# Edge loads in smaller ring slots, table zeroing split into throttled pieces, and startup DMA order on the sync queue

A Trainium2 kernel in raw Bass, reviewed for correctness before it was run.

## The reference

~~~python
import numpy as np
import jax
import jax.numpy as jnp
def _softmax(x, axis=-1):
    return jax.nn.softmax(x, axis=axis)
def _gelu(x):
    return jax.nn.gelu(x, approximate=True)
def _silu(x):
    return jax.nn.silu(x)
def _sigmoid(x):
    return jax.nn.sigmoid(x)
def _layernorm(x, axis=-1, eps=1e-05):
    m = jnp.mean(x, axis=axis, keepdims=True)
    v = jnp.var(x, axis=axis, keepdims=True)
    return (x - m) / jnp.sqrt(v + eps)
def _scatter_add(tgt, idx, src, axis=0):
    return tgt.at[idx].add(src)
def _segment_sum(src, seg, n):
    return jax.ops.segment_sum(src, seg, n)
kernel_name = 'mk_gnn_preln_d1_gnn_r8_6732b0'
def setup_inputs(seed: int=0):
    np.random.seed(seed)
    _w = jnp.asarray
    def _rec_inputs():
        import jax
        import jax.numpy as jnp
        _gk = jax.random.key(seed)
        x = -0.0003713 + 1 * jax.random.normal(jax.random.fold_in(_gk, 1), (12500, 256), jnp.float32)
        _s = jax.random.randint(jax.random.fold_in(_gk, 2), (100000,), 0, 12500, jnp.int32)
        _d = jax.random.randint(jax.random.fold_in(_gk, 3), (100000,), 0, 12500, jnp.int32)
        _loop = jnp.arange(12500, dtype=jnp.int32)
        src = jnp.concatenate([_s, _d, _loop])
        dst = jnp.concatenate([_d, _s, _loop])
        _o = jnp.argsort(dst, stable=True)
        src = src[_o]
        dst = dst[_o]
        edge_attr_128 = 9.41057e-06 + 1 * jax.random.normal(jax.random.fold_in(_gk, 11), (212500, 128), jnp.float32)
        node_vec1 = jax.random.uniform(jax.random.fold_in(_gk, 13), (12500, 1), jnp.float32, 0.0, 0.999973)
        node_vec1_n2 = jax.random.uniform(jax.random.fold_in(_gk, 14), (12500, 1), jnp.float32, 0.0, 0.999973)
        return (x, src, dst, edge_attr_128, node_vec1, node_vec1_n2)
    x, src, dst, edge_attr_128, node_vec1, node_vec1_n2 = _rec_inputs()
    def _L0_gnn_setup():
        import jax, jax.numpy as jnp
        import numpy as np
        NUM_NODES = 6250
        NUM_EDGES = 200000
        NODE_DIM = 256
        EDGE_DIM = 128
        MAX_IN_DEGREE = 512
        MAX_OUT_DEGREE = 512
        key = jax.random.key(seed)
        ks = jax.random.split(key, 12)
        x = jax.random.normal(ks[0], (NUM_NODES, NODE_DIM), dtype=jnp.float32)
        edge_index = jax.random.randint(ks[1], (2, NUM_EDGES), 0, NUM_NODES, dtype=jnp.int64 if jax.config.read('jax_enable_x64') else jnp.int32)
        edge_attr = jax.random.normal(ks[2], (NUM_EDGES, EDGE_DIM), dtype=jnp.float32)
        voronoi_values = jax.random.uniform(ks[3], (NUM_NODES, 1), dtype=jnp.float32)
        centralities = jax.random.uniform(ks[4], (NUM_NODES, 1), dtype=jnp.float32)
        z_in = jax.random.normal(ks[5], (MAX_IN_DEGREE, NODE_DIM), dtype=jnp.float32)
        z_out = jax.random.normal(ks[6], (MAX_OUT_DEGREE, NODE_DIM), dtype=jnp.float32)
        W_cent = jax.random.normal(ks[7], (1, NODE_DIM), dtype=jnp.float32) * 0.5
        b_cent = jnp.zeros((NODE_DIM,), dtype=jnp.float32)
        W_vor = jax.random.normal(ks[8], (1, NODE_DIM), dtype=jnp.float32) * 0.5
        b_vor = jnp.zeros((NODE_DIM,), dtype=jnp.float32)
        W_sum = jax.random.normal(ks[9], (EDGE_DIM, NODE_DIM), dtype=jnp.float32) * (1.0 / np.sqrt(EDGE_DIM))
        b_sum = jnp.zeros((NODE_DIM,), dtype=jnp.float32)
        return {'x': x, 'edge_index': edge_index, 'edge_attr': edge_attr, 'voronoi_values': voronoi_values, 'centralities': centralities, 'z_in': z_in, 'z_out': z_out, 'W_cent': W_cent, 'b_cent': b_cent, 'W_vor': W_vor, 'b_vor': b_vor, 'W_sum': W_sum, 'b_sum': b_sum}
    _L0_gnn_all = _L0_gnn_setup()
    _L0_gnn_in = {k: v for k, v in _L0_gnn_all.items() if k in ('z_in', 'z_out', 'W_cent', 'b_cent', 'W_vor', 'b_vor', 'W_sum', 'b_sum')}
    del _L0_gnn_all
    return {'x': x, 'src': src, 'dst': dst, 'edge_attr_128': edge_attr_128, 'node_vec1': node_vec1, 'node_vec1_n2': node_vec1_n2, 'L0_gnn_z_in': _L0_gnn_in['z_in'], 'L0_gnn_z_out': _L0_gnn_in['z_out'], 'L0_gnn_W_cent': _L0_gnn_in['W_cent'], 'L0_gnn_b_cent': _L0_gnn_in['b_cent'], 'L0_gnn_W_vor': _L0_gnn_in['W_vor'], 'L0_gnn_b_vor': _L0_gnn_in['b_vor'], 'L0_gnn_W_sum': _L0_gnn_in['W_sum'], 'L0_gnn_b_sum': _L0_gnn_in['b_sum']}
def reference(x, src, dst, edge_attr_128, node_vec1, node_vec1_n2, L0_gnn_z_in, L0_gnn_z_out, L0_gnn_W_cent, L0_gnn_b_cent, L0_gnn_W_vor, L0_gnn_b_vor, L0_gnn_W_sum, L0_gnn_b_sum):
    import jax
    import jax.numpy as jnp
    def _L0_gnn_ref(x, edge_index, edge_attr, voronoi_values, centralities, z_in, z_out, W_cent, b_cent, W_vor, b_vor, W_sum, b_sum):
        import jax, jax.numpy as jnp
        import numpy as np
        NUM_NODES = 6250
        NUM_EDGES = 200000
        NODE_DIM = 256
        EDGE_DIM = 128
        MAX_IN_DEGREE = 512
        MAX_OUT_DEGREE = 512
        num_nodes = x.shape[0]
        src = edge_index[0]
        dst = edge_index[1]
        ones = jnp.ones_like(src, dtype=jnp.int32)
        in_deg = jnp.minimum(jax.ops.segment_sum(ones, dst, num_segments=num_nodes), MAX_IN_DEGREE - 1)
        out_deg = jnp.minimum(jax.ops.segment_sum(ones, src, num_segments=num_nodes), MAX_OUT_DEGREE - 1)
        edge_proj = edge_attr @ W_sum + b_sum
        sum3d = jax.ops.segment_sum(edge_proj, src, num_segments=num_nodes)
        cent_term = jax.nn.sigmoid(centralities @ W_cent + b_cent)
        vor_term = jax.nn.sigmoid(voronoi_values @ W_vor + b_vor)
        return x + z_in[in_deg] + z_out[out_deg] + cent_term + vor_term + sum3d
    edge_index = jnp.stack([src, dst])
    h = jnp.maximum(_layernorm(x, axis=-1), 0.0)
    x = x + _L0_gnn_ref(h, edge_index, edge_attr_128, node_vec1, node_vec1_n2, L0_gnn_z_in, L0_gnn_z_out, L0_gnn_W_cent, L0_gnn_b_cent, L0_gnn_W_vor, L0_gnn_b_vor, L0_gnn_W_sum, L0_gnn_b_sum)
    return x
_drawn_inputs = setup_inputs
def setup_inputs(seed=0):
    import zlib
    import numpy as np
    out = dict(_drawn_inputs(seed))
    spreads = {'L0_gnn_b_cent': (0.0, 2.0), 'L0_gnn_b_vor': (0.0, 2.0), 'L0_gnn_b_sum': (0.0, 0.1)}
    factors = {'node_vec1': 8.0, 'node_vec1_n2': 8.0, 'L0_gnn_W_cent': 4.116, 'L0_gnn_W_vor': 4.361}
    for name, (base, spread) in spreads.items():
        noise = np.random.default_rng([zlib.crc32(name.encode()), seed]).standard_normal(out[name].shape)
        drawn = base * np.exp(spread * noise) if base else spread * noise
        out[name] = jnp.asarray(drawn.astype(out[name].dtype))
    for name, factor in factors.items():
        out[name] = (out[name] * factor).astype(out[name].dtype)
    return out
~~~

## The kernel before

This version passed the check below.

~~~python
from contextlib import ExitStack
import concourse.bass as bass
from concourse import mybir
ALU = mybir.AluOpType
ACT = mybir.ActivationFunctionType
F32 = mybir.dt.float32
BF16 = mybir.dt.bfloat16
I32 = mybir.dt.int32
P = 128
TABLES = 5
QUAD = 4
LOAD_TILES = 20
EDGE_SLOTS = 2
SUM_SLOTS = 4
NODE_P = 125
WIDE_P = 112
TAIL_WINDOWS = 7
X_WINDOWS = 10
GROUP = 32
EPS = 1e-5
def gnn_kernel(nc, x, src, dst, edge, cent, vor, z_in, z_out, w_cent, b_cent, w_vor, b_vor, w_sum, b_sum,
               tables, out):
    N, D = x.shape
    E, F = edge.shape
    DEG = z_in.shape[0]
    KZ = DEG // P
    FULL = E // P
    REST = E - FULL * P
    NT = FULL + (REST > 0)
    NQ = -(-NT // QUAD)
    NW = N // NODE_P
    ROWS = tables[0].shape[0]
    assert N == NW * NODE_P and NODE_P <= P and NW <= P and ROWS == NW * P >= N + P and F == P
    assert REST > 0 and FULL % LOAD_TILES == 0 and LOAD_TILES % QUAD == 0 and DEG % P == 0
    assert NW % X_WINDOWS == 0
    NTP = NQ * QUAD
    NLOAD = FULL // LOAD_TILES
    QPL = LOAD_TILES // QUAD
    ZERO_COPIES = 8
    ZERO_COLS = NW * F // ZERO_COPIES
    tail_sizes = [2]
    while sum(tail_sizes) < NW:
        left = NW - sum(tail_sizes)
        tail_sizes.append(min(TAIL_WINDOWS, left - 2) if left > 2 else left)
    tail_start = [sum(tail_sizes[:c]) for c in range(len(tail_sizes) + 1)]
    NTAIL = len(tail_sizes)
    table_of = [0] * 4 + [0, 1] * 4 + [0, 1, 2] * 4 + [0, 1, 2, 3] * 4
    table_of += [i % TABLES for i in range(NT - len(table_of))]
    turn = [table_of[:i].count(t) for i, t in enumerate(table_of)]
    def tiles(q):
        return range(min(QUAD, NT - q * QUAD))
    side = [[] for _ in range(NQ)]
    HIST_SLOTS = NQ // 2
    for h in range(NQ):
        side[h // 2].append(("hist", h))
    for w in range(NW):
        side[HIST_SLOTS - NW + w].append(("stats", w))
    side[HIST_SLOTS].append(("degrees", 0))
    for w in range(NW + 1):
        side[HIST_SLOTS + 1 + 2 * w].append(("node", w))
    assert not side[NQ - 1]
    with ExitStack() as ctx:
        def sb(name, shape, dt=F32):
            return ctx.enter_context(nc.sbuf_tensor(name, shape, dt))
        def sem(name):
            return ctx.enter_context(nc.semaphore(name))
        base = sb("base", [P, NW, D])
        edge_ring = sb("edge_ring", [P, EDGE_SLOTS * LOAD_TILES * F])
        edge_last = sb("edge_last", [P, F])
        summed = sb("summed", [P, SUM_SLOTS, QUAD * F])
        same = sb("same", [P, 2, QUAD * P])
        index_area = sb("index_area", [P, 4 * NTP])
        src_i = index_area[:, 0:NT].bitcast(I32)
        key_f = index_area[:, NTP:2 * NTP]
        halves = index_area[:, 2 * NTP:4 * NTP].bitcast(BF16).rearrange("p (k t) -> p k t", k=4)
        scratch = sb("scratch", [P, 5 * 512])
        dst_i = scratch[:, 0:NT].bitcast(I32)
        z_f = scratch[:, 0:2 * KZ * D]
        pre = scratch[:, 0:1024].rearrange("p (b n) -> p b n", b=2)
        gate = scratch[:, 1024:2048].rearrange("p (b n) -> p b n", b=2)
        normed = scratch[:, 2048:2560].rearrange("p (b n) -> p b n", b=2)
        z_parts = sb("z_parts", [P, 3, 2 * KZ * D], BF16)
        zeros = z_parts[:, :, :].rearrange("p a b -> p (a b)").bitcast(F32)[:, 0:ZERO_COLS]
        hot_hi = sb("hot_hi", [P, 2, P, 2, QUAD], BF16)
        hot_lo = sb("hot_lo", [P, 2, NW, 2, QUAD], BF16)
        z_hot = sb("z_hot", [P, 2, 2, KZ, NODE_P], BF16)
        ident = sb("ident", [P, P])
        ident_b = sb("ident_b", [P, P], BF16)
        weigh_bits = sb("weigh_bits", [P, P // GROUP], I32)
        look_bits = sb("look_bits", [P, P // GROUP], I32)
        weigh, look = weigh_bits[:, :].bitcast(F32), look_bits[:, :].bitcast(F32)
        seen = sb("seen", [P, 2, QUAD, P // GROUP])
        iota_hi = sb("iota_hi", [P, P, 2, QUAD], BF16)
        iota_lo = sb("iota_lo", [P, NW, 2, QUAD], BF16)
        dummy_i = sb("dummy_i", [P, 1], I32)
        dummy = sb("dummy_row", [P, 1])
        bins = sb("bins", [P, KZ])
        earlier = sb("earlier", [P, 2, QUAD])
        divert = sb("divert", [P, 2, QUAD])
        vec_cols = sb("vec_cols", [P, 2, NW])
        rows_b = sb("rows_b", [P, 5, D])
        w_sb = sb("w_sb", [P, D])
        stats = sb("stats", [P, 2, 6])
        meanvar = sb("meanvar", [P, NW, 2])
        rstd = sb("rstd", [P, 3, NW])
        shift = sb("shift", [P, NW])
        outdeg = sb("outdeg", [P, NW])
        degc = sb("degc", [P, 2, NW])
        pair = scratch[:, 0:4 * F].rearrange("p (b n) -> p b n", b=2)
        sumT = scratch[:, 4 * F:6 * F].rearrange("p (b n) -> p b n", b=2)
        tail = [edge_ring[:, 0:TAIL_WINDOWS * TABLES * F], index_area[:, 0:TAIL_WINDOWS * TABLES * F]]
        tail = [t.rearrange("p (w t f) -> p w t f", t=TABLES, f=F) for t in tail]
        bank = [ctx.enter_context(nc.psum_tensor(f"bank{i}", [P, 512], F32)) for i in range(8)]
        ps_src = bank[0:2]
        ps_sum = bank[2:4]
        ps_out_count, ps_in_count = bank[4][:, 0:NW], bank[5][:, 0:NW]
        ps_deg = [bank[6], bank[4]]
        ps_z = [bank[7], bank[5]]
        ps_seen = [b[:, 0:QUAD * (P // GROUP)].rearrange("p (t g) -> p t g", t=QUAD) for b in ps_src]
        ps_sumT = bank[0:2]
        ps_y = bank[2:4]
        s_idx_in = [sem("s_src_in"), sem("s_dst_in")]
        s_const_in = sem("s_const_in")
        s_z_in = sem("s_z_in")
        s_zeroed = [sem(f"s_zeroed{t}") for t in range(TABLES)]
        s_edge = [sem(f"s_edge{i}") for i in range(EDGE_SLOTS)]
        s_edge_last = sem("s_edge_last")
        s_x = [sem(f"s_x{i}") for i in range(NW // X_WINDOWS)]
        s_scatter = [sem(f"s_scatter{t}") for t in range(TABLES)]
        s_tail = [sem(f"s_tail{i}") for i in range(2)]
        s_out = sem("s_out")
        s_made = sem("s_made")
        s_fill = sem("s_fill")
        s_cleared = sem("s_cleared")
        s_keys = sem("s_keys")
        s_chain = sem("s_chain")
        s_srow = sem("s_srow")
        s_same = sem("s_same")
        s_seen = sem("s_seen")
        s_rows = sem("s_rows")
        s_comb = sem("s_comb")
        s_evac = sem("s_evac")
        s_hot = sem("s_hot")
        s_count = sem("s_count")
        s_mean = sem("s_mean")
        s_var = sem("s_var")
        s_root = sem("s_root")
        s_deg = sem("s_deg")
        s_degrow = sem("s_degrow")
        s_zhot = sem("s_zhot")
        s_z = sem("s_z")
        s_pre = sem("s_pre")
        s_norm = sem("s_norm")
        s_gate = sem("s_gate")
        s_node = sem("s_node")
        s_pair = sem("s_pair")
        s_sumT = sem("s_sumT")
        s_sumT_sb = sem("s_sumT_sb")
        s_y = sem("s_y")
        s_fin = sem("s_fin")
        def load_of(w):
            return max(c for c in range(NTAIL) if tail_start[c] <= w)
        def edges_of(g):
            s = g % EDGE_SLOTS
            n = LOAD_TILES * F
            return edge_ring[:, s * n:(s + 1) * n], edge[0:FULL * P, :].rearrange(
                "(p t) f -> p (t f)", p=P)[:, g * n:(g + 1) * n]
        def by_partition(ap):
            return ap.rearrange("(p w) d -> p w d", w=NW)
        def store(act, c):
            w0, w1 = tail_start[c:c + 2]
            act.wait_ge(s_fin, w1)
            for p0, p1 in ((0, WIDE_P), (WIDE_P, NODE_P)):
                act.dma_start(by_partition(out)[p0:p1, w0:w1, :], base[p0:p1, w0:w1, :]).then_inc(s_out, 16)
        block = ctx.enter_context(nc.Block())
        @block.sync
        def _(sp):
            for k, (v, to) in enumerate(((src, src_i), (dst, dst_i))):
                sp.dma_start(to[:, 0:FULL], v[0:FULL * P].rearrange("(p t) -> p t", p=P)).then_inc(s_idx_in[k], 16)
            def zero(t):
                sp.dma_start(tables[t].rearrange("r f -> (r f)").rearrange("(p a c) -> p a c", p=P, a=ZERO_COPIES),
                             zeros.unsqueeze(1).to_broadcast([P, ZERO_COPIES, ZERO_COLS])).then_inc(s_zeroed[t], 16)
            def load(g):
                a, b = edges_of(g)
                sp.dma_start(a, b).then_inc(s_edge[g % EDGE_SLOTS], 16)
            sp.wait_ge(s_cleared, 1)
            zero(0)
            load(0)
            for t in range(1, TABLES):
                zero(t)
            for g in range(1, EDGE_SLOTS):
                load(g)
            sp.wait_ge(s_cleared, 4)
            sp.dma_start(edge_last[0:REST, :], edge[FULL * P:E, :]).then_inc(s_edge_last, 16)
            for k, v in enumerate((cent, vor)):
                sp.dma_start(vec_cols[0:NODE_P, k, :], v.rearrange("(p w) o -> p (w o)", w=NW)).then_inc(s_const_in, 16)
            for k, v in enumerate((w_cent, w_vor, b_cent, b_vor, b_sum)):
                row = v if k < 2 else v.rearrange("(o d) -> o d", o=1)
                sp.dma_start(rows_b[:, k, :], row[0].partition_broadcast(P)).then_inc(s_const_in, 16)
            sp.dma_start(w_sb[:, :], w_sum).then_inc(s_const_in, 16)
            sp.wait_ge(s_keys, 2)
            for k, z in enumerate((z_in, z_out)):
                sp.dma_start(z_f[:, k * KZ * D:(k + 1) * KZ * D].rearrange("p (c d) -> p c d", c=KZ),
                             z.rearrange("(c p) d -> p c d", p=P)).then_inc(s_z_in, 16)
            for g in range(EDGE_SLOTS, NLOAD):
                i, r = divmod(g, 3)
                if r == 2 and i < len(s_x):
                    w0, w1 = i * X_WINDOWS, (i + 1) * X_WINDOWS
                    for p0, p1 in ((0, WIDE_P), (WIDE_P, NODE_P)):
                        sp.dma_start(base[p0:p1, w0:w1, :], by_partition(x)[p0:p1, w0:w1, :]).then_inc(s_x[i], 16)
                sp.wait_ge(s_comb, (g - EDGE_SLOTS + 1) * QPL)
                load(g)
            sp.wait_ge(s_comb, NQ)
            sp.wait_ge(s_rows, NQ)
            sp.wait_ge(s_count, NQ)
            for t in range(TABLES):
                sp.wait_ge(s_scatter[t], 16 * table_of.count(t))
            for c in range(NTAIL):
                w0, w1 = tail_start[c:c + 2]
                if c >= 2:
                    sp.wait_ge(s_sumT, tail_start[c - 1])
                for t in range(TABLES):
                    sp.dma_start(tail[c % 2][:, 0:w1 - w0, t, :], by_partition(tables[t])[:, w0:w1, :]).then_inc(s_tail[c % 2], 16)
            sp.wait_ge(s_out, 16 * 2 * NTAIL)
        @block.gpsimd
        def _(pool):
            g = nc.gpsimd
            g.iota(dummy_i[:, :], pattern=[[0, 1]], base=N, channel_multiplier=1).then_inc(s_made, 1)
            g.memset(ident[:, :], 0.0).then_inc(s_fill, 1)
            g.memset(weigh_bits[:, :], 0).then_inc(s_fill, 1)
            g.memset(look_bits[:, :], 0).then_inc(s_fill, 1)
            pool.wait_ge(s_fill, 3)
            fills = 3
            for a in range(P // GROUP):
                r = slice(a * GROUP, (a + 1) * GROUP)
                for bits, step in ((weigh_bits, -2), (look_bits, 2)):
                    g.iota(bits[r, a:a + 1], pattern=[[0, 1]], base=127 << 23,
                           channel_multiplier=step << 23).then_inc(s_fill, 1)
                    fills += 1
                    pool.wait_ge(s_fill, fills)
            g.affine_select(out=ident[:, :], in_=ident[:, :], compare_op=ALU.not_equal, fill=1.0, base=0,
                            pattern=[[-1, P]], channel_multiplier=1).then_inc(s_made, 1)
            g.iota(iota_hi[:, :, :, :], pattern=[[P, P], [0, 2 * QUAD]], base=0, channel_multiplier=0,
                   allow_small_or_imprecise_dtypes=True).then_inc(s_made, 1)
            g.iota(iota_lo[:, :, :, :], pattern=[[1, NW], [0, 2 * QUAD]], base=0, channel_multiplier=0,
                   allow_small_or_imprecise_dtypes=True).then_inc(s_made, 1)
            g.iota(bins[:, :], pattern=[[P, KZ]], base=0, channel_multiplier=1,
                   allow_small_or_imprecise_dtypes=True).then_inc(s_made, 1)
            for q in range(NQ):
                pool.wait_ge(s_rows, q + 1)
                pool.wait_ge(s_evac, q + 1)
                for i in range(len(tiles(q))):
                    c = q * QUAD + i
                    t = table_of[c]
                    if turn[c] == 0:
                        pool.wait_ge(s_zeroed[t], 16)
                    else:
                        pool.wait_ge(s_scatter[t], 16 * turn[c])
                    g.indirect_dma_start(tables[t][:, :], bass.IndirectOffsetOnAxis(src_i[:, c:c + 1], 0),
                                         summed[:, q % SUM_SLOTS, i * F:(i + 1) * F], None,
                                         compute_op=ALU.add).then_inc(s_scatter[t], 16)
        @block.vector
        def _(dve):
            v = nc.vector
            chained = [0]
            def link(ins):
                chained[0] += 1
                ins.then_inc(s_chain, 1)
                dve.wait_ge(s_chain, chained[0])
            v.memset(zeros, 0.0).then_inc(s_cleared, 1)
            dve.wait_ge(s_made, 1)
            v.tensor_copy(src_i[:, FULL:NT], dummy_i[:, :]).then_inc(s_cleared, 1)
            v.tensor_copy(dst_i[:, FULL:NT], dummy_i[:, :]).then_inc(s_cleared, 1)
            v.memset(edge_last[:, :], 0.0).then_inc(s_cleared, 1)
            v.tensor_copy(dummy[:, :], dummy_i[:, :])
            dve.wait_ge(s_made, 5)
            v.tensor_copy(ident_b[:, :], ident[:, :])
            for a in range(1, P // GROUP):
                link(v.memset(look[a * GROUP:(a + 1) * GROUP, 0:a], 4.0 ** GROUP))
            work = base[:, 0:4 * (NTP // D + 1), :].rearrange("p a b -> p (a b)")
            work_i, quot, rest, over = (work[:, k * NTP:k * NTP + NT] for k in range(4))
            work_i = work_i.bitcast(I32)
            def keys(k):
                whole = (src_i, dst_i)[k]
                dve.wait_ge(s_idx_in[k], 32)
                link(v.tensor_scalar(rest, whole, -(NW - 1) / 2, 1.0 / NW, ALU.add, ALU.mult))
                link(v.tensor_copy(work_i, rest))
                link(v.tensor_copy(quot, work_i))
                link(v.scalar_tensor_tensor(out=rest, in0=quot, scalar=-float(NW), in1=whole,
                                            op0=ALU.mult, op1=ALU.add))
                link(v.tensor_scalar(over, rest, float(NW), None, ALU.is_ge))
                link(v.tensor_tensor(quot, quot, over, ALU.add))
                link(v.scalar_tensor_tensor(out=rest, in0=over, scalar=-float(NW), in1=rest,
                                            op0=ALU.mult, op1=ALU.add))
                if k == 0:
                    link(v.scalar_tensor_tensor(out=key_f[:, 0:NT], in0=quot, scalar=float(P), in1=rest,
                                                op0=ALU.mult, op1=ALU.add))
                v.tensor_copy(halves[:, 2 + k, 0:NT], rest)
                v.tensor_scalar(halves[:, k, 0:NT], quot, float(P), None, ALU.mult).then_inc(s_keys, 1)
                dve.wait_ge(s_keys, k + 1)
            keys(0)
            def mark(ins):
                chained[0] += 1
                ins.then_inc(s_chain, 1)
                return chained[0]
            def need(count):
                dve.wait_ge(s_chain, count)
            def quad(q):
                n = len(tiles(q))
                c = q * QUAD
                dve.wait_ge(s_srow, q + 1)
                if q >= 2:
                    dve.wait_ge(s_comb, q - 1)
                v.tensor_tensor(same[:, q % 2, 0:n * P].rearrange("p (t j) -> p t j", t=n),
                                ps_src[q % 2][:, 0:n * P].rearrange("p (t j) -> p t j", t=n),
                                key_f[:, c:c + n].unsqueeze(2).to_broadcast([P, n, P]),
                                ALU.is_equal).then_inc(s_same, 1)
            def rows(q):
                n, b, c = len(tiles(q)), q % 2, q * QUAD
                dve.wait_ge(s_comb, q + 1)
                v.tensor_tensor(seen[:, b, 0:n, :], ps_seen[b][:, 0:n, :],
                                look.unsqueeze(1).to_broadcast([P, n, P // GROUP]), ALU.mult).then_inc(s_seen, 1)
                yield
                dve.wait_ge(s_seen, q + 1)
                m = mark(v.tensor_reduce(earlier[:, b, 0:n], seen[:, b, 0:n, :], mybir.AxisListType.X, ALU.add))
                yield
                need(m)
                if q >= 2:
                    dve.wait_ge(s_rows, q - 1)
                m = mark(v.tensor_scalar(divert[:, b, 0:n], earlier[:, b, 0:n], 2.0, dummy[:, 0:1],
                                         ALU.is_ge, ALU.mult))
                yield
                need(m)
                v.tensor_tensor(src_i[:, c:c + n], divert[:, b, 0:n], src_i[:, c:c + n],
                                ALU.max).then_inc(s_rows, 1)
            def hist(h):
                if h >= 2:
                    dve.wait_ge(s_count, h - 1)
                n, c = len(tiles(h)), h * QUAD
                for hot, iota, k, bins_ in ((hot_hi, iota_hi, 0, P), (hot_lo, iota_lo, 2, NW)):
                    last = v.tensor_tensor(hot[:, h % 2, :, :, 0:n],
                                           halves[:, k:k + 2, c:c + n].unsqueeze(1).to_broadcast([P, bins_, 2, n]),
                                           iota[:, :, :, 0:n], ALU.is_equal)
                    if k == 0:
                        yield
                last.then_inc(s_hot, 1)
                yield
            def stat(w):
                if w % X_WINDOWS == 0:
                    i = w // X_WINDOWS
                    dve.wait_ge(s_x[i], 32)
                if w >= 2:
                    dve.wait_ge(s_mean, w - 1)
                m = mark(v.bn_stats(stats[0:NODE_P, w % 2, :], base[0:NODE_P, w, :]))
                yield
                need(m)
                v.bn_aggr(meanvar[0:NODE_P, w, :], stats[0:NODE_P, w % 2, :]).then_inc(s_mean, 1)
                yield
                if w == NW - 1:
                    dve.wait_ge(s_mean, NW)
                    v.tensor_scalar(rstd[0:NODE_P, 0, :], meanvar[0:NODE_P, :, 1], EPS, None, ALU.add).then_inc(s_var, 1)
            def z_split():
                dve.wait_ge(s_z_in, 32)
                for t in range(TABLES):
                    dve.wait_ge(s_zeroed[t], 16)
                link(v.tensor_copy(z_parts[:, 0, :], z_f))
                link(v.tensor_tensor(z_f, z_f, z_parts[:, 0, :], ALU.subtract))
                link(v.tensor_copy(z_parts[:, 1, :], z_f))
                link(v.tensor_tensor(z_f, z_f, z_parts[:, 1, :], ALU.subtract))
                link(v.tensor_copy(z_parts[:, 2, :], z_f))
            def degrees():
                z_split()
                dve.wait_ge(s_count, NQ)
                v.tensor_copy(outdeg[:, :], ps_out_count)
                v.tensor_scalar(degc[:, 0, :], ps_in_count, DEG - 1.0, None, ALU.min)
                v.tensor_scalar(degc[:, 1, :], ps_out_count, DEG - 1.0, None, ALU.min)
                dve.wait_ge(s_root, 1)
                link(v.reciprocal(rstd[0:NODE_P, 2, :], rstd[0:NODE_P, 1, :]))
                v.scalar_tensor_tensor(out=shift[0:NODE_P, :], in0=meanvar[0:NODE_P, :, 0], scalar=-1.0,
                                       in1=rstd[0:NODE_P, 2, :], op0=ALU.mult, op1=ALU.mult).then_inc(s_deg, 1)
                dve.wait_ge(s_deg, 1)
                dve.wait_ge(s_const_in, 16 * 8)
            def node_args(w):
                b = w % 2
                if w >= 2:
                    dve.wait_ge(s_gate, w - 1)
                for k in range(2):
                    last = v.scalar_tensor_tensor(out=pre[0:NODE_P, b, k * D:(k + 1) * D], in0=rows_b[0:NODE_P, k, :],
                                                  scalar=vec_cols[0:NODE_P, k, w:w + 1], in1=rows_b[0:NODE_P, 2 + k, :],
                                                  op0=ALU.mult, op1=ALU.add)
                    if k == 0:
                        yield
                last.then_inc(s_pre, 1)
                yield
                dve.wait_ge(s_degrow, w + 1)
                if w >= 2:
                    dve.wait_ge(s_z, w - 1)
                for k in range(2):
                    last = v.tensor_tensor(z_hot[:, b, k, :, :],
                                           ps_deg[b][:, k * P:k * P + NODE_P].unsqueeze(1).to_broadcast([P, KZ, NODE_P]),
                                           bins[:, :].unsqueeze(2).to_broadcast([P, KZ, NODE_P]), ALU.is_equal)
                    if k == 0:
                        yield
                last.then_inc(s_zhot, 1)
                yield
            def node_sum(w):
                b = w % 2
                acc = base[0:NODE_P, w, :]
                dve.wait_ge(s_norm, w + 1)
                m = mark(v.tensor_tensor(acc, acc, normed[0:NODE_P, b, :], ALU.add))
                dve.wait_ge(s_gate, w + 1)
                for part in (gate[0:NODE_P, b, 0:D], gate[0:NODE_P, b, D:2 * D]):
                    yield
                    need(m)
                    m = mark(v.tensor_tensor(acc, acc, part, ALU.add))
                yield
                need(m)
                m = mark(v.scalar_tensor_tensor(out=acc, in0=rows_b[0:NODE_P, 4, :], scalar=outdeg[0:NODE_P, w:w + 1],
                                                in1=acc, op0=ALU.mult, op1=ALU.add))
                yield
                need(m)
                dve.wait_ge(s_z, w + 1)
                v.tensor_tensor(acc, ps_z[b][0:NODE_P, 0:D], acc, ALU.add).then_inc(s_node, 1)
                yield
            def in_turn(*works):
                works = list(works)
                while works:
                    works = [x for x in works if next(x, "done") != "done"]
            def side_work(q):
                for what, i in side[q]:
                    if what == "hist":
                        yield from hist(i)
                    elif what == "stats":
                        yield from stat(i)
                    elif what == "degrees":
                        degrees()
                    else:
                        works = ([node_args(i)] if i < NW else []) + ([node_sum(i - 1)] if i > 0 else [])
                        while works:
                            works = [x for x in works if next(x, "done") != "done"]
                            yield
            quad(0)
            for q in range(NQ):
                if q + 1 < NQ:
                    quad(q + 1)
                if q == 0:
                    keys(1)
                in_turn(rows(q), side_work(q))
            def finish(w):
                dve.wait_ge(s_y, w + 1)
                v.tensor_tensor(base[0:NODE_P, w, :], ps_y[w % 2][0:NODE_P, 0:D], base[0:NODE_P, w, :], ALU.add).then_inc(s_fin, 1)
            dve.wait_ge(s_node, NW)
            for w in range(NW):
                c = load_of(w)
                dve.wait_ge(s_tail[c % 2], 16 * TABLES * (c // 2 + 1))
                if w >= 2:
                    dve.wait_ge(s_sumT, w - 1)
                part = tail[c % 2][:, w - tail_start[c], 0:4, :].rearrange("p t f -> p (t f)")
                v.tensor_tensor(pair[:, w % 2, :], part[:, 0:2 * F], part[:, 2 * F:4 * F], ALU.add).then_inc(s_pair, 1)
                if w >= 2:
                    finish(w - 2)
            finish(NW - 2)
            finish(NW - 1)
        @block.scalar
        def _(act):
            a = nc.scalar
            act.wait_ge(s_cleared, 3)
            for k, (v, to) in enumerate(((src, src_i), (dst, dst_i))):
                act.dma_start(to[0:REST, FULL:NT], v[FULL * P:E].rearrange("(p t) -> p t", t=1)).then_inc(s_idx_in[k], 16)
            for q in range(NQ):
                n = len(tiles(q))
                act.wait_ge(s_comb, q + 1)
                if q >= SUM_SLOTS:
                    for i in range(QUAD):
                        c = (q - SUM_SLOTS) * QUAD + i
                        act.wait_ge(s_scatter[table_of[c]], 16 * (turn[c] + 1))
                a.activation(summed[:, q % SUM_SLOTS, 0:n * F], ps_sum[q % 2][:, 0:n * F], ACT.Copy).then_inc(s_evac, 1)
                for what, i in side[q]:
                    if what == "degrees":
                        act.wait_ge(s_var, 1)
                        a.activation(rstd[0:NODE_P, 1, :], rstd[0:NODE_P, 0, :], ACT.Sqrt).then_inc(s_root, 1)
                    elif what == "node" and i < NW:
                        b = i % 2
                        if i == 0:
                            act.wait_ge(s_deg, 1)
                        if i >= 2:
                            act.wait_ge(s_node, i - 1)
                        a.activation(normed[0:NODE_P, b, :], base[0:NODE_P, i, :], ACT.Relu, bias=shift[0:NODE_P, i:i + 1],
                                     scale=rstd[0:NODE_P, 2, i:i + 1]).then_inc(s_norm, 1)
                        act.wait_ge(s_pre, i + 1)
                        a.activation(gate[0:NODE_P, b, :], pre[0:NODE_P, b, :], ACT.Sigmoid).then_inc(s_gate, 1)
            for w in range(NW):
                act.wait_ge(s_sumT, w + 1)
                if w >= 2:
                    act.wait_ge(s_y, w - 1)
                a.activation(sumT[:, w % 2, :], ps_sumT[w % 2][:, 0:P], ACT.Copy).then_inc(s_sumT_sb, 1)
                c = load_of(w)
                if c > 0 and w == tail_start[c] + 1:
                    store(act, c - 1)
            store(act, NTAIL - 1)
        @block.tensor
        def _(pe):
            t_ = nc.tensor
            def spread(q):
                if q >= 2:
                    pe.wait_ge(s_seen, q - 1)
                for t in tiles(q):
                    c = q * QUAD + t
                    for k, part in enumerate((0, 2)):
                        last = t_.matmul(ps_src[q % 2][:, t * P:(t + 1) * P],
                                         halves[:, part, c:c + 1].to_broadcast([P, P]),
                                         ident_b[:, :], start=(k == 0), stop=(k == 1))
                last.then_inc(s_srow, 1)
            def combine(q):
                pe.wait_ge(s_same, q + 1)
                g = q // QPL
                if g < NLOAD:
                    pe.wait_ge(s_edge[g % EDGE_SLOTS], 16 * (g // EDGE_SLOTS + 1))
                else:
                    pe.wait_ge(s_edge_last, 16)
                if q >= 2:
                    pe.wait_ge(s_evac, q - 1)
                for t in tiles(q):
                    c = q * QUAD + t
                    if c < FULL:
                        at = (g % EDGE_SLOTS) * LOAD_TILES + c % LOAD_TILES
                        row = edge_ring[:, at * F:(at + 1) * F]
                    else:
                        row = edge_last[:, :]
                    t_.matmul(ps_sum[q % 2][:, t * F:(t + 1) * F], same[:, q % 2, t * P:(t + 1) * P], row,
                              start=True, stop=True)
                    last = t_.matmul(ps_seen[q % 2][:, t, :], same[:, q % 2, t * P:(t + 1) * P], weigh,
                                     start=True, stop=True)
                last.then_inc(s_comb, 1)
            def count(h):
                pe.wait_ge(s_hot, h + 1)
                for t in tiles(h):
                    for k, acc in enumerate((ps_out_count, ps_in_count)):
                        c = h * QUAD + t
                        last = t_.matmul(acc, hot_hi[:, h % 2, :, k, t], hot_lo[:, h % 2, :, k, t],
                                         start=(c == 0), stop=(c == NT - 1))
                last.then_inc(s_count, 1)
            def spread_degrees(w):
                if w >= 2:
                    pe.wait_ge(s_zhot, w - 1)
                for k in range(2):
                    last = t_.matmul(ps_deg[w % 2][:, k * P:k * P + NODE_P], degc[:, k, w:w + 1].to_broadcast([P, P]),
                                     ident[:, 0:NODE_P], start=True, stop=True)
                last.then_inc(s_degrow, 1)
            def pick_z(w):
                pe.wait_ge(s_zhot, w + 1)
                if w >= 2:
                    pe.wait_ge(s_node, w - 1)
                b, n = w % 2, 0
                for k in range(2):
                    for c in range(KZ):
                        for part in range(3):
                            at = (k * KZ + c) * D
                            last = t_.matmul(ps_z[b][0:NODE_P, 0:D], z_hot[:, b, k, c, :], z_parts[:, part, at:at + D],
                                             start=(n == 0), stop=(n == 6 * KZ - 1))
                            n += 1
                last.then_inc(s_z, 1)
            pe.wait_ge(s_keys, 1)
            pe.wait_ge(s_made, 5)
            spread(0)
            spread(1)
            for q in range(NQ):
                combine(q)
                for what, i in side[q - 1] if q > 0 else ():
                    if what == "hist":
                        count(i)
                    elif what == "degrees":
                        pe.wait_ge(s_deg, 1)
                        spread_degrees(0)
                    elif what == "node" and i < NW:
                        if i + 1 < NW:
                            spread_degrees(i + 1)
                        pick_z(i)
                if q + 2 < NQ:
                    spread(q + 2)
            def transpose_sum(w):
                pe.wait_ge(s_pair, w + 1)
                if w >= 2:
                    pe.wait_ge(s_sumT_sb, w - 1)
                c = load_of(w)
                parts = [pair[:, w % 2, 0:F], pair[:, w % 2, F:2 * F]]
                parts += [tail[c % 2][:, w - tail_start[c], t, :] for t in range(4, TABLES)]
                for k, part in enumerate(parts):
                    last = t_.matmul(ps_sumT[w % 2][:, 0:P], part, ident[:, :],
                                     start=(k == 0), stop=(k == len(parts) - 1))
                last.then_inc(s_sumT, 1)
            def project(w):
                pe.wait_ge(s_sumT_sb, w + 1)
                if w >= 2:
                    pe.wait_ge(s_fin, w - 1)
                t_.matmul(ps_y[w % 2][0:NODE_P, 0:D], sumT[:, w % 2, 0:NODE_P], w_sb[:, :], start=True, stop=True).then_inc(s_y, 1)
            transpose_sum(0)
            for w in range(NW):
                if w + 1 < NW:
                    transpose_sum(w + 1)
                project(w)
_INS = ['x', 'src', 'dst', 'edge_attr_128', 'node_vec1', 'node_vec1_n2', 'L0_gnn_z_in', 'L0_gnn_z_out',
        'L0_gnn_W_cent', 'L0_gnn_b_cent', 'L0_gnn_W_vor', 'L0_gnn_b_vor', 'L0_gnn_W_sum', 'L0_gnn_b_sum']
def kernel(**inputs):
    import numpy as _np
    import concourse.bacc as _bacc
    from concourse import mybir as _mybir
    from concourse.bass_utils import run_bass_kernel_spmd as _run
    nc = _bacc.Bacc("TRN2", target_bir_lowering=False, num_devices=1)
    arrays, aps = {}, {}
    for name in _INS:
        a = _np.ascontiguousarray(inputs[name])
        arrays[f"in_{name}_dram"] = a
        aps[name] = nc.dram_tensor(f"in_{name}_dram", a.shape, _mybir.dt.from_np(a.dtype), kind="ExternalInput").ap()
    n, d = inputs['x'].shape
    f = inputs['edge_attr_128'].shape[1]
    out = nc.dram_tensor("out_0_dram", (n, d), _mybir.dt.float32, kind="ExternalOutput").ap()
    tables = [nc.dram_tensor(f"table{t}", (n // NODE_P * P, f), _mybir.dt.float32).ap() for t in range(TABLES)]
    gnn_kernel(nc, aps['x'], aps['src'], aps['dst'], aps['edge_attr_128'], aps['node_vec1_n2'], aps['node_vec1'],
               aps['L0_gnn_z_in'], aps['L0_gnn_z_out'], aps['L0_gnn_W_cent'], aps['L0_gnn_b_cent'],
               aps['L0_gnn_W_vor'], aps['L0_gnn_b_vor'], aps['L0_gnn_W_sum'], aps['L0_gnn_b_sum'], tables, out)
    r = _run(nc, [arrays], core_ids=[0])
    return r.results[0]["out_0_dram"]
~~~

## The change

The edge ring keeps its size but becomes four slots of ten tiles instead of two of twenty, so that edge loads are finer and more can be in flight. Zeroing the five DRAM tables is cut into forty pieces, with at most two in flight. The source indices and the first edge load go out before the pieces, and the destination indices and later edge loads can then start between pieces; the edge loads no longer queue behind whole tables. The loads of `x` are respaced to the new load numbering, and the consumers' waits are rewritten for slots that no longer line up with quads.

~~~diff
--- before.py
+++ after.py
@@ -8,10 +8,10 @@
 I32 = mybir.dt.int32
 P = 128
 TABLES = 5
 QUAD = 4
-LOAD_TILES = 20
-EDGE_SLOTS = 2
+LOAD_TILES = 10
+EDGE_SLOTS = 4
 SUM_SLOTS = 4
 NODE_P = 125
 WIDE_P = 112
 TAIL_WINDOWS = 7
@@ -30,13 +30,12 @@
     NQ = -(-NT // QUAD)
     NW = N // NODE_P
     ROWS = tables[0].shape[0]
     assert N == NW * NODE_P and NODE_P <= P and NW <= P and ROWS == NW * P >= N + P and F == P
-    assert REST > 0 and FULL % LOAD_TILES == 0 and LOAD_TILES % QUAD == 0 and DEG % P == 0
+    assert REST > 0 and FULL % LOAD_TILES == 0 and DEG % P == 0
     assert NW % X_WINDOWS == 0
     NTP = NQ * QUAD
     NLOAD = FULL // LOAD_TILES
-    QPL = LOAD_TILES // QUAD
     ZERO_COPIES = 8
     ZERO_COLS = NW * F // ZERO_COPIES
     tail_sizes = [2]
     while sum(tail_sizes) < NW:
@@ -121,9 +120,9 @@
         ps_y = bank[2:4]
         s_idx_in = [sem("s_src_in"), sem("s_dst_in")]
         s_const_in = sem("s_const_in")
         s_z_in = sem("s_z_in")
-        s_zeroed = [sem(f"s_zeroed{t}") for t in range(TABLES)]
+        s_zeroed = [sem(f"s_zeroed{i}") for i in range(2)]
         s_edge = [sem(f"s_edge{i}") for i in range(EDGE_SLOTS)]
         s_edge_last = sem("s_edge_last")
         s_x = [sem(f"s_x{i}") for i in range(NW // X_WINDOWS)]
         s_scatter = [sem(f"s_scatter{t}") for t in range(TABLES)]
@@ -174,23 +173,24 @@
                 act.dma_start(by_partition(out)[p0:p1, w0:w1, :], base[p0:p1, w0:w1, :]).then_inc(s_out, 16)
         block = ctx.enter_context(nc.Block())
         @block.sync
         def _(sp):
-            for k, (v, to) in enumerate(((src, src_i), (dst, dst_i))):
-                sp.dma_start(to[:, 0:FULL], v[0:FULL * P].rearrange("(p t) -> p t", p=P)).then_inc(s_idx_in[k], 16)
-            def zero(t):
-                sp.dma_start(tables[t].rearrange("r f -> (r f)").rearrange("(p a c) -> p a c", p=P, a=ZERO_COPIES),
-                             zeros.unsqueeze(1).to_broadcast([P, ZERO_COPIES, ZERO_COLS])).then_inc(s_zeroed[t], 16)
+            sp.dma_start(src_i[:, 0:FULL], src[0:FULL * P].rearrange("(p t) -> p t", p=P)).then_inc(s_idx_in[0], 16)
             def load(g):
                 a, b = edges_of(g)
                 sp.dma_start(a, b).then_inc(s_edge[g % EDGE_SLOTS], 16)
+            load(0)
             sp.wait_ge(s_cleared, 1)
-            zero(0)
-            load(0)
-            for t in range(1, TABLES):
-                zero(t)
-            for g in range(1, EDGE_SLOTS):
-                load(g)
+            pieces = [(t, a) for t in range(TABLES) for a in range(ZERO_COPIES)]
+            for n, (t, a) in enumerate(pieces):
+                if n >= 2:
+                    sp.wait_ge(s_zeroed[n % 2], 16 * (n // 2))
+                table = tables[t].rearrange("r f -> (r f)").rearrange("(p a c) -> p a c", p=P, a=ZERO_COPIES)
+                sp.dma_start(table[:, a, :], zeros).then_inc(s_zeroed[n % 2], 16)
+                if n == 1:
+                    sp.dma_start(dst_i[:, 0:FULL], dst[0:FULL * P].rearrange("(p t) -> p t", p=P)).then_inc(s_idx_in[1], 16)
+                if n % 8 == 7 and n // 8 + 1 < EDGE_SLOTS:
+                    load(n // 8 + 1)
             sp.wait_ge(s_cleared, 4)
             sp.dma_start(edge_last[0:REST, :], edge[FULL * P:E, :]).then_inc(s_edge_last, 16)
             for k, v in enumerate((cent, vor)):
                 sp.dma_start(vec_cols[0:NODE_P, k, :], v.rearrange("(p w) o -> p (w o)", w=NW)).then_inc(s_const_in, 16)
@@ -202,14 +202,15 @@
             for k, z in enumerate((z_in, z_out)):
                 sp.dma_start(z_f[:, k * KZ * D:(k + 1) * KZ * D].rearrange("p (c d) -> p c d", c=KZ),
                              z.rearrange("(c p) d -> p c d", p=P)).then_inc(s_z_in, 16)
             for g in range(EDGE_SLOTS, NLOAD):
-                i, r = divmod(g, 3)
-                if r == 2 and i < len(s_x):
+                i, r = divmod(g, 4)
+                if r == 0 and 0 < i <= len(s_x):
+                    i -= 1
                     w0, w1 = i * X_WINDOWS, (i + 1) * X_WINDOWS
                     for p0, p1 in ((0, WIDE_P), (WIDE_P, NODE_P)):
                         sp.dma_start(base[p0:p1, w0:w1, :], by_partition(x)[p0:p1, w0:w1, :]).then_inc(s_x[i], 16)
-                sp.wait_ge(s_comb, (g - EDGE_SLOTS + 1) * QPL)
+                sp.wait_ge(s_comb, ((g - EDGE_SLOTS + 1) * LOAD_TILES - 1) // QUAD + 1)
                 load(g)
             sp.wait_ge(s_comb, NQ)
             sp.wait_ge(s_rows, NQ)
             sp.wait_ge(s_count, NQ)
@@ -252,9 +253,10 @@
                 for i in range(len(tiles(q))):
                     c = q * QUAD + i
                     t = table_of[c]
                     if turn[c] == 0:
-                        pool.wait_ge(s_zeroed[t], 16)
+                        for half in s_zeroed:
+                            pool.wait_ge(half, 16 * (t + 1) * ZERO_COPIES // 2)
                     else:
                         pool.wait_ge(s_scatter[t], 16 * turn[c])
                     g.indirect_dma_start(tables[t][:, :], bass.IndirectOffsetOnAxis(src_i[:, c:c + 1], 0),
                                          summed[:, q % SUM_SLOTS, i * F:(i + 1) * F], None,
@@ -360,10 +362,10 @@
                     dve.wait_ge(s_mean, NW)
                     v.tensor_scalar(rstd[0:NODE_P, 0, :], meanvar[0:NODE_P, :, 1], EPS, None, ALU.add).then_inc(s_var, 1)
             def z_split():
                 dve.wait_ge(s_z_in, 32)
-                for t in range(TABLES):
-                    dve.wait_ge(s_zeroed[t], 16)
+                for half in s_zeroed:
+                    dve.wait_ge(half, 16 * TABLES * ZERO_COPIES // 2)
                 link(v.tensor_copy(z_parts[:, 0, :], z_f))
                 link(v.tensor_tensor(z_f, z_f, z_parts[:, 0, :], ALU.subtract))
                 link(v.tensor_copy(z_parts[:, 1, :], z_f))
                 link(v.tensor_tensor(z_f, z_f, z_parts[:, 1, :], ALU.subtract))
@@ -512,21 +514,20 @@
                                          ident_b[:, :], start=(k == 0), stop=(k == 1))
                 last.then_inc(s_srow, 1)
             def combine(q):
                 pe.wait_ge(s_same, q + 1)
-                g = q // QPL
-                if g < NLOAD:
-                    pe.wait_ge(s_edge[g % EDGE_SLOTS], 16 * (g // EDGE_SLOTS + 1))
-                else:
-                    pe.wait_ge(s_edge_last, 16)
                 if q >= 2:
                     pe.wait_ge(s_evac, q - 1)
                 for t in tiles(q):
                     c = q * QUAD + t
                     if c < FULL:
+                        g = c // LOAD_TILES
+                        if t == 0 or c % LOAD_TILES == 0:
+                            pe.wait_ge(s_edge[g % EDGE_SLOTS], 16 * (g // EDGE_SLOTS + 1))
                         at = (g % EDGE_SLOTS) * LOAD_TILES + c % LOAD_TILES
                         row = edge_ring[:, at * F:(at + 1) * F]
                     else:
+                        pe.wait_ge(s_edge_last, 16)
                         row = edge_last[:, :]
                     t_.matmul(ps_sum[q % 2][:, t * F:(t + 1) * F], same[:, q % 2, t * P:(t + 1) * P], row,
                               start=True, stop=True)
                     last = t_.matmul(ps_seen[q % 2][:, t, :], same[:, q % 2, t * P:(t + 1) * P], weigh,
~~~

## The check

The check is the build for the chip, then a run in the instruction-level simulator with its race detector on. The run must end, and the outputs must be finite and agree with the reference within bounds. The ways it can end:

A. it passes
B. a data race: two accesses to the same memory (SBUF, PSUM or DRAM) that nothing orders, a PSUM bank conflict among them
C. a semaphore race: a wait that different increments can meet, or an increment or clear that is not ordered with a wait and can change what the wait sees
D. deadlock or hang: instructions wait on each other for ever, whether the build finds the cycle, the simulator stops, or the run times out
E. NaN or inf turns up in an output or on the way
F. wrong values: finite, but they differ from the reference by more than the check allows
G. a read of memory that was never written or still holds another tile's data, or an access out of bounds
H. the build refuses the kernel: no space, an operand or instruction that the hardware rules do not allow, or a check of the builder such as low-precision accumulation
I. the chip stops the program with an error

## The review, before the run

Constants: E = 212500 gives FULL = 1660, REST = 20, NT = 1661, NQ = 416 and NW = 100. With LOAD_TILES = 10, NLOAD = 166 and the remaining asserts hold. `edge_ring` stays 4·10·128 = 5120 columns, so the tail overlay of 4480 columns still fits. No use of `QPL` or of the old per-table `s_zeroed` indexing remains.

**Edge ring, the riskiest area, since ten tiles is not a whole number of quads.**
- Reader: `combine` sets `g = c // LOAD_TILES` and waits when `t == 0 or c % LOAD_TILES == 0`. Tile 10 is q = 2, t = 2 and gets its own wait in mid-quad. A tile that skips the wait shares g with the tile before it in the same quad. Every load is awaited at least at c = 10g.
- Reuse: load g overwrites load g−4, whose last tile is (g−3)·10−1. The wait is `((g - EDGE_SLOTS + 1) * LOAD_TILES - 1) // QUAD + 1`. At g = 4 it is 3, so quads 0 to 2 (tiles 0 to 11) are done. At g = 165 it is 405, which covers tile 1619. The straddling quad is included and the rounding is right.
- Increments: load g+4 is issued only after PE consumed load g, so each `s_edge` semaphore has one DMA in flight. The value 16·(g//4+1) has a single meaning.
- Progress: quad q needs loads up to (4q+3)//10. Those need only quads more than six earlier, so there is no cycle. Loads 0 to 3 need no `s_comb`; loads 1, 2 and 3 follow zero pieces 7, 15 and 23.
- Tile 1660 is alone in quad 415 and takes the `s_edge_last` wait.

**Zeroing.**
- Piece n waits `s_zeroed[n % 2]` for 16·(n//2), so piece n−2 has fully landed before the same semaphore is used again. Partial increments of two DMAs cannot mix.
- Table t owns pieces 8t to 8t+7, four on each semaphore. Pool's threshold is 16·(t+1)·8//2 = 64(t+1), exactly the pieces through table t on that half, and Pool waits on both halves.
- `z_split` waits for 320 on each half, which is all twenty pieces, before it overwrites `z_parts`, the source of the zeros.
- Shapes: 12800·128 elements over 128 partitions and 8 copies leave 1600, equal to ZERO_COLS. `table[:, a, :]` and `zeros` are both [128, 1600], and the eight values of a cover the table.
- The loop waits only on its own DMAs, after `s_cleared` ≥ 1 from the memset.

**Index loads.** `dst` is issued at n == 1 without a further wait. `s_idx_in[1]` still gets 16 from SP and 16 from ACT against 32. The destination columns 0 to FULL−1 are disjoint from the DVE fill and the ACT remainder. SP's `s_keys` ≥ 2 wait comes after this load is issued and still protects `scratch` before `z_f` lands there.

**x loads.** g = 4, 8, …, 40 give i = 0 to 9 after the decrement, so all ten groups load once, with two DMAs against a wait of 32. The first follows `s_keys` ≥ 2, as before, so the `work` area in `base` is no longer needed. Group i is issued after `s_comb` ≥ 10i, while its statistics begin at q = 108 + 10i, so DVE cannot block its own data.

**Tail and PSUM.** SP still waits `s_comb`, `s_rows`, `s_count` ≥ NQ before reusing the edge ring and index area. The bank handshakes (`s_same`, `s_seen`, `s_evac`) are untouched. A wait inside `combine` splits no accumulation group, because each of those matmuls has start and stop set. Arithmetic and edge-to-partition layout are unchanged. The semaphore count falls by one, and `load(0)` before `s_cleared` touches only `edge_ring`.

The place deserving the least trust is the mid-quad edge wait paired with the rounded-up `s_comb` threshold; the numbers close it.

A 93%, B 2%, C 1.5%, D 1%, E 0.3%, F 1%, G 0.4%, H 0.6%, I 0.2%.

Forecast: A

## The result

The version passed the check.

## An earlier try

An earlier version of this change failed with a semaphore race:

~~~text
SemaphoreRace: SP (I-59) waits for semaphore $104 s_zeroed0 >= 16, which can be met by SP (I-55) (incremented it to 16) and also by SP (I-56) (incremented it to 32): on hardware the wait may pass after either.
~~~

From that version to this one:

~~~diff
--- before.py
+++ after.py
@@ -121,7 +121,7 @@
         s_idx_in = [sem("s_src_in"), sem("s_dst_in")]
         s_const_in = sem("s_const_in")
         s_z_in = sem("s_z_in")
-        s_zeroed = [sem(f"s_zeroed{t}") for t in range(TABLES)]
+        s_zeroed = [sem(f"s_zeroed{i}") for i in range(2)]
         s_edge = [sem(f"s_edge{i}") for i in range(EDGE_SLOTS)]
         s_edge_last = sem("s_edge_last")
         s_x = [sem(f"s_x{i}") for i in range(NW // X_WINDOWS)]
@@ -183,10 +183,9 @@
             pieces = [(t, a) for t in range(TABLES) for a in range(ZERO_COPIES)]
             for n, (t, a) in enumerate(pieces):
                 if n >= 2:
-                    before, k = pieces[n - 2]
-                    sp.wait_ge(s_zeroed[before], 16 * (k + 1))
+                    sp.wait_ge(s_zeroed[n % 2], 16 * (n // 2))
                 table = tables[t].rearrange("r f -> (r f)").rearrange("(p a c) -> p a c", p=P, a=ZERO_COPIES)
-                sp.dma_start(table[:, a, :], zeros).then_inc(s_zeroed[t], 16)
+                sp.dma_start(table[:, a, :], zeros).then_inc(s_zeroed[n % 2], 16)
                 if n == 1:
                     sp.dma_start(dst_i[:, 0:FULL], dst[0:FULL * P].rearrange("(p t) -> p t", p=P)).then_inc(s_idx_in[1], 16)
                 if n % 8 == 7 and n // 8 + 1 < EDGE_SLOTS:
@@ -255,7 +254,8 @@
                     c = q * QUAD + i
                     t = table_of[c]
                     if turn[c] == 0:
-                        pool.wait_ge(s_zeroed[t], 16 * ZERO_COPIES)
+                        for half in s_zeroed:
+                            pool.wait_ge(half, 16 * (t + 1) * ZERO_COPIES // 2)
                     else:
                         pool.wait_ge(s_scatter[t], 16 * turn[c])
                     g.indirect_dma_start(tables[t][:, :], bass.IndirectOffsetOnAxis(src_i[:, c:c + 1], 0),
@@ -363,8 +363,8 @@
                     v.tensor_scalar(rstd[0:NODE_P, 0, :], meanvar[0:NODE_P, :, 1], EPS, None, ALU.add).then_inc(s_var, 1)
             def z_split():
                 dve.wait_ge(s_z_in, 32)
-                for t in range(TABLES):
-                    dve.wait_ge(s_zeroed[t], 16 * ZERO_COPIES)
+                for half in s_zeroed:
+                    dve.wait_ge(half, 16 * TABLES * ZERO_COPIES // 2)
                 link(v.tensor_copy(z_parts[:, 0, :], z_f))
                 link(v.tensor_tensor(z_f, z_f, z_parts[:, 0, :], ALU.subtract))
                 link(v.tensor_copy(z_parts[:, 1, :], z_f))
~~~

## Which parts matter

Each of these was run through the same check:

- the change without its part at lines 178 to 192 (from `for k, (v, to) in enumerate(((src, src_i), (dst, dst_i))):`) of the kernel before: was refused by the build ("IndexError: list index out of range /   line 619, in kernel: gnn_kernel(nc, aps['x'], aps['src'], aps['dst'], aps['edge_attr_128'], aps['node_vec1_n2'], aps['node_vec1'], /   line 175, in gnn_kernel: @block.sync")
- the change without its part at lines 256 to 365 (from `pool.wait_ge(s_zeroed[t], 16)`) of the kernel before: was refused by the build ("IndexError: list index out of range /   line 619, in kernel: gnn_kernel(nc, aps['x'], aps['src'], aps['dst'], aps['edge_attr_128'], aps['node_vec1_n2'], aps['node_vec1'], /   line 226, in gnn_kernel: @block.gpsimd")

## Why

Three places carry the risk: the zero pieces, the finer edge ring and the moved startup loads. The earlier try bears on the first. The other two rest on the pass and on counting.

**Zero pieces.** The loop runs forty pieces with at most two in flight. Here `sp.wait_ge(s_zeroed[n % 2], 16 * (n // 2))` waits on the semaphore that piece n itself then increments.
- At n = 2 the wait is `s_zeroed[0]` ≥ 16, and only piece 0 has been issued against that semaphore. At every later n the wait likewise counts all the pieces issued so far against its semaphore, so each semaphore has at most one DMA in flight and each multiple of 16 has one meaning.
- The earlier try also kept two pieces in flight, but counted them on one semaphore per table. At n = 2 it took k = 0 of table 0 and waited `s_zeroed[0]` ≥ 16 while pieces 0 and 1 were both incrementing it. The tool refused that wait because it "can be met by" either.
- All hunks between that try and this version concern this counting, so the split by parity removed the fault.

The consumers had to be recounted.
- Table t owns pieces 8t to 8t+7, four on each semaphore. Pool's `16 * (t + 1) * ZERO_COPIES // 2` is 64(t+1), first reached by pieces 8t+6 and 8t+7. The next piece on each half is issued only after SP's own wait at that value.
- For table 0, waiting on the even half only would leave the table's last piece, piece 7, unordered with the first scatter-add into it; SP's own waits order the table's earliest pieces (not run).
- `z_split` waits for 320 on both halves before overwriting `z_parts`, the bytes under `zeros`.

**Edge ring.** Ten tiles are two and a half quads.
- Reader: `if t == 0 or c % LOAD_TILES == 0` gives tile 10, the third tile of quad 2, its own wait on load 1. With only the `t == 0` test, quad 2 would wait for load 0 and then read tiles 10 and 11 unguarded (not run).
- Reuse: `((g - EDGE_SLOTS + 1) * LOAD_TILES - 1) // QUAD + 1` is 3 at g = 4, so quad 2, which reads tiles 8 and 9 of load 0, has finished. Rounding down would give 2 and let load 4 overwrite tiles still to be read (not run).
- Load g+4 is issued after the quad that last waited on load g, so each `s_edge` semaphore also has one DMA in flight.

**Moved loads.**
- `load(0)` writes only `edge_ring`, so it needs no `s_cleared`.
- `dst` still gives `s_idx_in[1]` its 16 beside ACT's 16, against a wait for 32.
- The `x` groups go out at g = 4, 8, …, 40, which is i = 0 to 9. All of them follow `sp.wait_ge(s_keys, 2)`, so the DVE work area in `base` is finished with.

**What the evidence does not settle.** The two runs with a part left out ended in IndexError, because old code indexed per table into a list now two long. They show that the hunks belong together, not that any particular threshold is needed. No run shown removes the mid-quad wait or changes the `s_comb` rounding.

## On a chip

The pass shows ordering and values in the simulator, and nothing shown tells whether the 819,200-byte pieces and the finer loads make the kernel faster on a chip. The hazard that the earlier try was refused for is real there: the Trainium skill's page "DMA: Bandwidth & Descriptors" reports stale data on trn2 when two DMAs in flight shared one semaphore. Its advice of one semaphore per in-flight slot is what the parity split follows.

## The review in hindsight

The forecast was right. The deciding step was "piece n−2 has fully landed before the same semaphore is used again. Partial increments of two DMAs cannot mix", which is exactly the property the earlier try lacked. The thresholds 64(t+1) and 320 and the edge values 3 and 405 were worked with numbers and agree with the code.

The runs do not test the ranking. The review called the mid-quad edge wait and the `s_comb` rounding the place "deserving the least trust", while the only race shown, in the earlier try, was in the zeroing semaphores, which this version has right. The edge arithmetic was still worth the care, since a slip there would leave ring accesses unordered, though no run tested that.

## What to carry to other kernels

When a DMA stream is throttled to k transfers in flight, give each in-flight slot its own semaphore and wait on the one about to be incremented again. A running count shared by overlapping transfers can make an intermediate wait ambiguous, as the refused wait of the earlier try showed. After regrouping the semaphores, recount every consumer's threshold and check that it waits on all of them. Where a load no longer holds a whole number of compute groups, check the straddling group on both sides: a wait inside it for the reader, and a rounded-up count before the slot is reused.
